# A change to a kernel

A Trainium2 kernel in raw Bass. Each change is traced through the code before it is run; then its result is given, and at the end why.

## The inputs

From the reference program:

~~~python
kernel_name = 'mk_gnn_preln_d4_gnn_r8_eb46f0'
~~~

The reference program's inputs, by name, type and shape:

~~~text
x: float32 [12500, 32]
src: int32 [400000]
dst: int32 [400000]
edge_attr_10: float32 [400000, 10]
edge_attr_3: float32 [400000, 3]
edge_attr_32: float32 [400000, 32]
edge_attr_4: float32 [400000, 4]
edge_attr_8: float32 [400000, 8]
edge_weight: float32 [400000]
L0_gnn_eps: float32 [1]
L1_gnn_W1: float32 [10, 16]
L1_gnn_W2: float32 [16, 896]
L3_gnn_fc_w1: float32 [8, 256]
L3_gnn_fc_w2: float32 [256, 256]
~~~

## The kernel

This version passes the check below. Parts that the changes do not touch are left out, as marked.

~~~python
from contextlib import ExitStack
import concourse.bass as bass
from concourse import mybir
F32 = mybir.dt.float32
BF16 = mybir.dt.bfloat16
I32 = mybir.dt.int32
U8 = mybir.dt.uint8
ALU = mybir.AluOpType
ACT = mybir.ActivationFunctionType
AX = mybir.AxisListType
N, D, E = 12500, 32, 400000
P = 128
T = 5
GE = P * T
# ... lines 15 to 17 left out
UNROLL = 4
# ... lines 19 to 31 left out
MUL1, OUT1, HID1, EMB1 = 16, 8, 16, 10
MUL3, HID3, EMB3 = 8, 256, 8
EMB = {1: EMB1, 3: EMB3}
EMB_ROWS = (EMB1 + EMB3) * T
SPLIT = 3
# ... lines 37 to 42 left out
    def slot(self, n):
        return self.base % n
    def times(self, per, more=0):
        at = per * self.base + more
        return at if self.i is None else self.i * (per * UNROLL) + at
    def turn(self, n):
        at = self.base // n
        return at if self.i is None else self.i * (UNROLL // n) + at
def wait_count(eng, sem, count):
    if isinstance(count, int) and count <= 0:
        return
    eng.wait_ge(sem, count)
# ... lines 55 to 64 left out
def spread(ap, shape, axis):
    return ap.unsqueeze(axis).to_broadcast(shape)
# ... lines 67 to 76 left out
def setup_pass(nc, a):
    with ExitStack() as ctx:
        sem = Sems(nc, "setup")
        sb = lambda name, shape, dt=F32: ctx.enter_context(nc.sbuf_tensor(name, shape, dt))
        zeros = sb("zeros", [P, 2 * D])
        vec = sb("vec", [NP, EJ * 3])
# ... lines 83 to 89 left out
        def _(pool):
# ... lines 91 to 100 left out
            pool.wait_ge(iotas, SPLIT + 2)
# ... lines 102 to 160 left out
        sem = Sems(nc, f"node{layer}")
        sb = lambda name, shape, dt=F32: ctx.enter_context(nc.sbuf_tensor(f"L{layer}_{name}", shape, dt))
# ... lines 163 to 247 left out
def edge_pass(nc, a, layer):
    to_src = layer == 2
    gathers = {0: ["src"], 1: ["src", "dst"], 2: ["dst"], 3: ["src"]}[layer]
    to = "src" if to_src else "dst"
    attrs = {0: ["e32"], 1: ["unit", "weight"], 2: [], 3: ["e4"]}[layer]
    width = {"e32": 32, "unit": 3, "weight": 1, "e4": 4}
    emb = {1: EMB1, 3: EMB3}.get(layer)
    LOADS = 16 * (3 + len(attrs) + bool(emb))
    GATHERED = 16 * T * len(gathers)
    SCATTERED = 16 * T
    STEPS = {0: 9, 1: 14, 2: 6, 3: 10}[layer]
    with ExitStack() as ctx:
        sem = a["sems"][layer]
        sb = lambda name, shape, dt=F32: ctx.enter_context(nc.sbuf_tensor(f"g{layer}_{name}", shape, dt))
        ps = lambda name, shape, dt=F32: ctx.enter_context(nc.psum_tensor(f"g{layer}_{name}", shape, dt))
# ... lines 263 to 274 left out
        before = sb("before", [P, P])
# ... lines 276 to 280 left out
        v, load_used, got_used, same_ready, slot_ready, msg_ready, sum_ready, summed_ready, const, const2, weights_in, weights_ready = (
            sem(n) for n in ("v", "load_used", "got_used", "same_ready", "slot_ready", "msg_ready", "sum_ready", "summed_ready",
# ... lines 283 to 294 left out
        if layer == 1:
# ... lines 296 to 302 left out
            v16 = sb("v16", [P, T, MUL1, 3])
            dots = sb("dots", [P, T, MUL1, 3])
# ... lines 305 to 308 left out
            gate = [sb(f"gate{s}", [P, T, 16]) for s in range(2)]
# ... lines 310 to 313 left out
        if layer == 3:
# ... lines 315 to 320 left out
            dots = sb("dots", [P, T, MUL3, 3])
# ... lines 322 to 334 left out
        def _(sp):
# ... lines 336 to 338 left out
            def load(g):
# ... lines 340 to 345 left out
                for n in ("src", "dst"):
                    sp.dma_start(idx[n][s][:], pick(a[n], at)).then_inc(loaded[s], 16)
                sp.dma_start(row[s][:].rearrange("p t q -> p (t q)"),
                             a[f"{to}_row"][bass.ds(at, 1), :].to_broadcast([P, GE])).then_inc(loaded[s], 16)
                for n in attrs:
                    sp.dma_start(attr[n][s][:].rearrange("p t c -> p (t c)"), pick(a[n], at)).then_inc(loaded[s], 16)
                if emb:
                    sp.dma_start(embt[s][:], pick(a[f"emb{layer}"], at)).then_inc(loaded[s], 16)
# ... lines 354 to 403 left out
        def _(dve):
# ... lines 405 to 431 left out
            def body(g):
# ... lines 433 to 459 left out
                if layer == 0:
                    link(vec.tensor_add(got["src"][s2][:], got["src"][s2][:], attr["e32"][s][:]))
                    vec.tensor_scalar_max(msg[s2][:], got["src"][s2][:], 0.0).then_inc(msg_ready, 1)
                    dve.wait_ge(msg_ready, g.times(1, 1))
# ... lines 464 to 467 left out
                if layer == 1:
# ... lines 469 to 496 left out
                    vec.tensor_scalar_mul(msg[s2][:, :, 8:32], vout[:].rearrange("p t w k -> p t (w k)"), 0.25).then_inc(msg_ready, 1)
                    dve.wait_ge(msg_ready, g.times(1, 1))
                    vec.sem_inc(got_used)
                    vec.sem_inc(load_used)
                if layer == 3:
# ... lines 502 to 525 left out
                    vec.tensor_add(msg[s2][:, :, 8:32].rearrange("p t (w k) -> p t w k", k=3), vout[:],
                                   rv[:].rearrange("p (t k) w -> p t w k", k=3)).then_inc(msg_ready, 1)
                    dve.wait_ge(msg_ready, g.times(1, 1))
# ... lines 529 to 536 left out
        def _(pe):
            def sum_repeats(g):
# ... lines 539 to 542 left out
                else:
                    pe.wait_ge(msg_ready, g.times(1, 1))
# ... lines 545 to 602 left out
        def _(act):
# ... lines 604 to 609 left out
            def body(g):
                s2 = g.slot(2)
                if layer == 1:
                    act.wait_ge(h_mm, g.times(1, 1))
                    wait_count(act, w_mm, g.times(T, -T))
                    nc.scalar.activation(ht[s2][:], p_h[:, 0:GE], ACT.Relu,
                                         scale=0.2 ** 0.5 / 4.0).then_inc(ht_ready, 1)
# ... lines 617 to 619 left out
                    wait_count(act, msg_ready, g.times(1, -1))
                    nc.scalar.activation(gate[s2][:], red[:, :, 0:16], ACT.Tanh, scale=1.0 / 32 ** 0.5).then_inc(gate_ready, 1)
                elif layer == 3:
                    act.wait_ge(h_mm, g.times(1, 1))
                    wait_count(act, w_mm, g.times(1, -1))
                    for k in range(2):
                        last = nc.scalar.activation(ht[s2][:, k, :], p_h[k][:, 0:GE], ACT.Relu,
                                                    scale=0.5 / 16.0 * (1.0 / 128.0) ** 0.5 / (E / N) ** 0.5)
# ... lines 628 to 648 left out
def done(eng, sem, g):
    eng.wait_ge(sem, g.times(1, 1))
def free(eng, sem, g, slots):
    wait_count(eng, sem, g.times(1, 1 - slots))
def arrived(eng, sems, g, adds):
    eng.wait_ge(sems[g.slot(len(sems))], g.turn(len(sems)) * adds + adds)
# ... lines 655 to 657 left out
def window_setup(nc, a):
    with ExitStack() as ctx:
        sem = Sems(nc, "win")
        sb = lambda name, shape, dt=F32: ctx.enter_context(nc.sbuf_tensor(f"win_{name}", shape, dt))
        GP = G // NP
# ... lines 663 to 667 left out
        negrel = sb("negrel", [NP, GP, GE])
# ... lines 669 to 691 left out
        def _(dve):
# ... lines 693 to 700 left out
            vec.tensor_tensor(negrel[:], spread(low[:], [NP, GP, GE], 2), dst[:], ALU.subtract).then_inc(v, 1)
            vec.tensor_tensor(rel_row[:], row[:], spread(low[:], [NP, GP, GE], 2), ALU.subtract).then_inc(v, 1)
# ... lines 703 to 705 left out
def pair_setup(nc, a):
    CHUNKS, BLOCKS = 10, PAIRS // NP // 10
    PIECES = ((0, 2), (2, 4), (4, BLOCKS))
    GATHERED = 16 * BLOCKS
    with ExitStack() as ctx:
        sem = Sems(nc, "pair")
        sb, ps = tensors(nc, ctx, "pair")
# ... lines 713 to 864 left out
def window_sums(nc, a, layer):
    with ExitStack() as ctx:
        sem = a["sems"][layer]
        PARTS, PJ = 4, NJ // 4
# ... lines 869 to 871 left out
        if layer == 1:
            mix = [ctx.enter_context(nc.sbuf_tensor(f"f{layer}_mix{s}", [NP, PJ, 3, 64], F32)) for s in range(2)]
# ... lines 874 to 900 left out
        def _(dve):
# ... lines 902 to 923 left out
            for c in range(PARTS):
# ... lines 925 to 927 left out
                for bank in range(2):
                    j0, j1 = 16 * bank, min(16 * bank + 16, PJ)
                    own = p_part[:, c % 2, bank, 0:(j1 - j0) * D].rearrange("p (j d) -> p j d", d=D)
                    to = sums[:, c * PJ + j0:c * PJ + j1, :]
# ... lines 932 to 936 left out
        sem = a["sems"][layer]
# ... lines 938 to 952 left out
        sem = a["sems"][layer]
# ... lines 954 to 966 left out
class WindowPass:
    def __init__(self, nc, a, layer, sb, p_accs, width=D, hots=2):
        self.nc, self.a, self.width, sem = nc, a, width, a["sems"][layer]
# ... lines 970 to 975 left out
    def one_hot(self, act, g, negrel):
        dist = self.dist[g.slot(2)]
        free(act, self.hot_ready, g, 2)
        for t in range(T):
            last = self.nc.scalar.activation(dist[:, t, :], self.a["row_iota"][:, 0:WIN], ACT.Abs, bias=negrel[:, t:t + 1])
        last.then_inc(self.dist_ready, 1)
        done(act, self.dist_ready, g)
        free(act, self.acc_ready, g, self.hots)
        self.nc.scalar.activation(self.hot[g.slot(self.hots)][:], dist[:], ACT.Relu, scale=-1.0, bias=1.0).then_inc(self.hot_ready, 1)
# ... lines 985 to 993 left out
    def add_window(self, dve, g):
        base = dve.value_load(self.a["base_sb"][0:1, bass.ds(g.times(1), 1)], min_val=0, max_val=N - 1)
        done(dve, self.acc_ready, g)
        free(dve, self.acc_added, g, 1)
        nodes = self.a["acc_t"][0:self.width, bass.ds(base, WIN)]
        self.nc.vector.tensor_add(nodes, nodes, self.p_accs[g.slot(self.accs)]).then_inc(self.acc_added, 1)
class QuarterSums:
    def __init__(self, nc, a, layer, sb, p_mix, p_acc, width):
        self.nc, self.a, self.width, sem = nc, a, width, a["sems"][layer]
# ... lines 1003 to 1008 left out
    def one_hot(self, act, g, negrel):
        dist = self.dist[g.slot(2)]
        free(act, self.hot_ready, g, 2)
        for t in range(T):
            last = self.nc.scalar.activation(dist[:, t, :], self.a["row_iota"][:, 0:WIN], ACT.Abs, bias=negrel[:, t:t + 1])
        last.then_inc(self.dist_ready, 1)
        done(act, self.dist_ready, g)
        free(act, self.mix_ready, g, UNROLL)
        self.nc.scalar.activation(self.hot[g.slot(UNROLL)][:], dist[:], ACT.Relu, scale=-1.0, bias=1.0).then_inc(self.hot_ready, 1)
# ... lines 1018 to 1031 left out
    def add_window(self, dve, g):
        base = dve.value_load(self.a["base_sb"][0:1, bass.ds(g.times(1), 1)], min_val=0, max_val=N - 1)
        done(dve, self.acc_ready, g)
        free(dve, self.acc_added, g, 1)
        nodes = self.a["acc_t"][0:self.width, bass.ds(base, WIN)]
        self.nc.vector.tensor_add(nodes, nodes, self.p_acc).then_inc(self.acc_added, 1)
# ... lines 1038 to 1040 left out
def window_pass_0(nc, a):
    LOADS, GATHERED = 16 * 3, 16 * T
    PIECES = ((0, 2), (2, 4), (4, 5))
    with ExitStack() as ctx:
        sem = a["sems"][0]
        sb, ps = tensors(nc, ctx, "w0")
# ... lines 1047 to 1049 left out
        negrel = [sb(f"negrel{s}", [P, T]) for s in range(UNROLL)]
# ... lines 1051 to 1056 left out
        emb = [sb(f"emb{s}", [EMB_ROWS, P]) for s in range(UNROLL)]
# ... lines 1058 to 1072 left out
        iota_ready, pair_hot_ready, count_mm, count_moved, added, msg_ready, zero_ready, deg_ready, deg_moved, deg_turned, deg_copied, deg_out = (
            sem(n) for n in ("iota_ready", "pair_hot_ready", "count_mm", "count_moved", "added", "msg_ready", "zero_ready",
# ... lines 1075 to 1077 left out
        def _(sp):
            def step(at):
                if g := at(0):
# ... lines 1081 to 1083 left out
                    sp.dma_start(idx[s][:], pick(a["src"], k)).then_inc(idx_in[s], 16)
                    free(sp, msg_ready, g, UNROLL)
                    free(sp, w.hot_ready, g, UNROLL)
                    sp.dma_start(edge[s][:].rearrange("p t d -> p (t d)"), pick(a["e32"], k)).then_inc(loaded[s], 16)
                    sp.dma_start(negrel[s][:], pick(a["negrel"], k)).then_inc(loaded[s], 16)
                    sp.dma_start(pair[s][:], a["pair_cols"][:, bass.ds(g.times(PAIRS_G), PAIRS_G), :]).then_inc(loaded[s], 16)
                    free(sp, emb_left, g, UNROLL)
                    sp.dma_start(emb[s][:], pick(a["emb_pack"], k)).then_inc(emb_in[s], 16)
# ... lines 1092 to 1118 left out
        def _(dve):
# ... lines 1120 to 1122 left out
            def step(at):
                if g := at(1):
# ... lines 1125 to 1129 left out
                    vec.tensor_copy(emb_parts[s][:, 0, :], emb[s][:]).then_inc(emb_high, 1)
# ... lines 1131 to 1134 left out
                    vec.tensor_sub(emb_rest[:], emb[s][:], emb_parts[s][:, 0, :]).then_inc(emb_left, 1)
# ... lines 1136 to 1144 left out
                    vec.tensor_scalar_max(msg[s2][:], rows[s][:], 0.0).then_inc(msg_ready, 1)
# ... lines 1146 to 1204 left out
    vec = nc.vector
# ... lines 1206 to 1211 left out
        last = vec.tensor_copy(w2[:, k, 192:256].rearrange("h (o u) -> h o u", u=8), r[3])
    return last
class StackedEmbedding:
    BLOCKS = ((0, 3, 0), (3, 2, 1), (5, 1, 2))
    def __init__(self, nc, a, layer, sb, columns, depth=None):
        self.nc, self.a, self.layer, sem = nc, a, layer, a["sems"][layer]
# ... lines 1218 to 1220 left out
        self.emb = [sb(f"emb{s}", [self.depth, GE], BF16) for s in range(UNROLL)]
        self.whole, self.rest = sb("w1_whole", [n, columns]), sb("w1_rest", [n, columns])
        self.parts = sb("w1_parts", [n, SPLIT, columns], BF16)
        self.weights = sb("w1", [self.depth, columns], BF16)
        self.whole_in, self.split, self.placed, self.cleared = sem("w1_whole_in"), sem("w1_split"), sem("w1_placed"), sem("w1_cleared")
    def load(self, sp, g, sem):
        table = self.a["emb_parts"][self.layer]
        for first, parts, _ in self.BLOCKS:
            sp.dma_start(self.emb[g.slot(UNROLL)][first * self.rows:(first + parts) * self.rows, :],
                         table[bass.ds(g.times(1), 1), 0:parts, :, :].rearrange("g s e n -> (g s e) n")).then_inc(sem, 16)
    def load_weights(self, sp, source, shape):
        for block in range(6):
            to = self.whole[block * self.rows:(block + 1) * self.rows, :]
            sp.dma_start(to if shape is None else to.rearrange("k (u h) -> k u h", u=shape[1]), source).then_inc(self.whole_in, 16)
        sp.wait_ge(self.split, 4)
        sp.wait_ge(self.cleared, 1)
        for first, parts, part in self.BLOCKS:
            at = slice(first * self.rows, (first + parts) * self.rows)
            sp.dma_start(self.weights[at, :], self.parts[at, part, :]).then_inc(self.placed, 16)
    def split_weights(self, dve):
        vec, parts = self.nc.vector, self.parts
        for tile in self.emb:
            vec.memset(tile[:], 0.0)
        vec.memset(self.weights[:], 0.0).then_inc(self.cleared, 1)
# ... lines 1245 to 1247 left out
        vec.tensor_sub(self.rest[:], self.whole[:], parts[:, 0, :]).then_inc(self.split, 1)
        dve.wait_ge(self.split, 2)
        vec.tensor_copy(parts[:, 1, :], self.rest[:]).then_inc(self.split, 1)
        dve.wait_ge(self.split, 3)
        vec.tensor_sub(parts[:, 2, :], self.rest[:], parts[:, 1, :]).then_inc(self.split, 1)
    def ready(self, pe):
        pe.wait_ge(self.placed, 3 * 16)
def window_pass_3(nc, a):
    LOADS, GATHERED = 16 * 5, 16 * T
    BANKS, WBANKS = ((0, 2), (2, 4), (4, T)), 4
    SCALAR, VECTOR = 8 * 16, 3 * 8 * 9
    MIX = SCALAR + VECTOR
    with ExitStack() as ctx:
        sem = a["sems"][3]
        sb, ps = tensors(nc, ctx, "w3")
# ... lines 1263 to 1269 left out
        hidden = StackedEmbedding(nc, a, 3, sb, HID3)
        negrel = [sb(f"negrel{s}", [P, T]) for s in range(UNROLL)]
# ... lines 1272 to 1275 left out
        ht = [sb(f"ht{s}", [P, 2, GE]) for s in range(UNROLL)]
        x16 = sb("x16", [P, T, 16])
        sv = sb("sv", [P, T, 3, MUL3])
        dots = sb("dots", [P, T, MUL3, 3])
# ... lines 1280 to 1284 left out
        dots_ready, x_ready, w_used, red_ready, msg_ready, h_mm, ht_ready, w_mm, weights_in, weights_ready = (
            sem(n) for n in ("dots_ready", "x_ready", "w_used", "red_ready", "msg_ready", "h_mm", "ht_ready",
# ... lines 1287 to 1289 left out
        def _(sp):
            sp.dma_start(w2_in[:], a["w2_3"]).then_inc(weights_in, 16)
            hidden.load_weights(sp, a["w1_3"], None)
            def step(at):
                if g := at(0):
# ... lines 1295 to 1297 left out
                    sp.dma_start(idx[s][:], pick(a["src"], k)).then_inc(idx_in[s], 16)
                    free(sp, msg_ready, g, UNROLL)
                    free(sp, w.hot_ready, g, UNROLL)
                    sp.dma_start(harm[s][:].rearrange("p t d -> p (t d)"), pick(a["e4"], k)).then_inc(loaded[s], 16)
                    hidden.load(sp, g, loaded[s])
                    sp.dma_start(negrel[s][:], pick(a["negrel"], k)).then_inc(loaded[s], 16)
            pipeline(sp, step)
        @block.gpsimd
        def _(pool):
            def step(at):
                if g := at(0):
                    s = g.slot(UNROLL)
                    free(pool, msg_ready, g, UNROLL)
                    pool.nop(nofuse=True)
                    arrived(pool, idx_in, g, 16)
# ... lines 1313 to 1318 left out
        def _(dve):
            vec = nc.vector
            hidden.split_weights(dve)
            dve.wait_ge(weights_in, 16)
            load_weights_3(nc, w2_in, w2).then_inc(weights_ready, 1)
            def factors(g):
                gs, sh = rows[g.slot(UNROLL)], harm[g.slot(UNROLL)]
                arrived(dve, loaded, g, LOADS)
                arrived(dve, gathered, g, GATHERED)
                free(dve, msg_ready, g, 1)
                v8 = gs[:, :, 8:32].rearrange("p t (u k) -> p t u k", k=3)
                vec.tensor_mul(dots[:], v8, spread(sh[:, :, 1:4], [P, T, 8, 3], 2)).then_inc(dots_ready, 1)
                vec.tensor_mul(x16[:, :, 0:8], gs[:, :, 0:8], sh[:, :, 0:1].to_broadcast([P, T, 8]))
                vec.tensor_mul(sv[:].rearrange("p t k u -> p t u k"), v8, sh[:, :, 0:1].unsqueeze(3).to_broadcast([P, T, 8, 3]))
                done(dve, dots_ready, g)
                vec.tensor_reduce(x16[:, :, 8:16], dots[:], AX.X, ALU.add).then_inc(x_ready, 1)
                done(dve, x_ready, g)
                free(dve, w.mix_ready, g, 2)
            def products(g, b):
                gs, to = rows[g.slot(UNROLL)], mix[g.slot(2)]
# ... lines 1339 to 1341 left out
                vec.tensor_mul(to[:, t0:t1, 0:SCALAR].rearrange("p t (w u) -> p t w u", u=16),
# ... lines 1343 to 1345 left out
                for t in range(t0, t1):
                    last = vec.tensor_mul(to[:, t, SCALAR:MIX].rearrange("p (k w u) -> p k w u", k=3, u=9)[:, :, :, 0:8],
# ... lines 1348 to 1357 left out
            def step(at):
# ... lines 1359 to 1368 left out
                if g := at(3):
                    w.add_window(dve, g)
                if g := at(2):
                    done(dve, red_ready, g)
                    vec.tensor_mul(mix[g.slot(2)][:, :, SCALAR:MIX].rearrange("p t (k w u) -> p t w k u", k=3, u=9)[:, :, :, :, 8],
                                   spread(rt[:], [P, T, 8, 3], 3), spread(harm[g.slot(UNROLL)][:, :, 1:4], [P, T, 8, 3], 2)).then_inc(msg_ready, 1)
            pipeline(dve, step)
        @block.scalar
        def _(act):
            def step(at):
                if g := at(1):
                    wait_count(act, w_mm, g.times(len(BANKS), len(BANKS) * (1 - UNROLL)))
                    for b, (t0, t1) in enumerate(BANKS):
                        act.wait_ge(h_mm, g.times(len(BANKS), b + 1))
                        nc.scalar.activation(ht[g.slot(UNROLL)][:, :, t0 * P:t1 * P], p_h[b], ACT.Relu,
                                             scale=0.5 / 16.0 * (1.0 / 128.0) ** 0.5 / (E / N) ** 0.5).then_inc(ht_ready, 1)
                if g := at(2):
                    arrived(act, loaded, g, LOADS)
                    w.one_hot(act, g, negrel[g.slot(UNROLL)])
            pipeline(act, step)
        @block.tensor
        def _(pe):
# ... lines 1391 to 1401 left out
            hidden.ready(pe)
            def step(at):
                if g := at(1):
                    s = g.slot(UNROLL)
                    arrived(pe, loaded, g, LOADS)
                    for b, (t0, t1) in enumerate(BANKS):
                        wait_count(pe, ht_ready, g.times(len(BANKS), b + 1 - len(BANKS)))
                        for k in range(2):
                            last = nc.tensor.matmul(p_h[b][:, k, :], hidden.weights[:, k * P:(k + 1) * P], hidden.emb[s][:, t0 * P:t1 * P],
# ... lines 1411 to 1414 left out
                if g := at(3):
                    done(pe, msg_ready, g)
# ... lines 1417 to 1423 left out
class WindowGather:
    def __init__(self, nc, a, layer, sb, ps, p_rows=None):
        self.nc, self.a, self.layer, sem = nc, a, layer, a["sems"][layer]
        self.rel_row = [sb(f"rel_row{s}", [SPLIT * WIN, GE], BF16) for s in range(UNROLL)]
        self.nodes = [sb(f"nodes{s}", [SPLIT * WIN, D], BF16) for s in range(UNROLL)]
        self.hot = [sb(f"hot_t{s}", [SPLIT * WIN, GE], BF16) for s in range(2)]
        self.p_rows = ps("p_rows", [P, T, D])[:] if p_rows is None else p_rows
        self.hot_ready, self.rows_ready = sem("hot_t_ready"), sem("rows_ready")
    def load(self, sp, g, sem):
        s, k = g.slot(UNROLL), g.times(1)
        sp.nop(nofuse=True)
        base = sp.value_load(self.a["base_sb"][0:1, bass.ds(k, 1)], min_val=0, max_val=N - 1)
        sp.dma_start(self.rel_row[s][:], self.a["rel_row"][bass.ds(k, 1), :].to_broadcast([SPLIT * WIN, GE])).then_inc(sem, 16)
        for part in range(SPLIT):
            sp.dma_start(self.nodes[s][part * WIN:(part + 1) * WIN, :],
                         self.a["split"][self.layer][bass.ds(base, WIN), part * D:(part + 1) * D]).then_inc(sem, 16)
    def one_hot(self, dve, g):
        free(dve, self.rows_ready, g, 2)
        self.nc.vector.tensor_scalar(self.hot[g.slot(2)][:], self.rel_row[g.slot(UNROLL)][:], self.a["node_iota"][:, 0:1], None,
                                     ALU.is_equal).then_inc(self.hot_ready, 1)
# ... lines 1444 to 1450 left out
def window_pass_1(nc, a):
    LOADS_A, LOADS_B, GATHERED = 16 * 7, 16 * 3, 16 * T
    SGT, G_ROWS, T_AT, QUAD, WIDE = 24, 16, 16, 32, 64
    ENDS, OWN = 16, 9 + 27
    MIX, SLOT = 8 * OWN, 8 + OWN
    with ExitStack() as ctx:
        sem = a["sems"][1]
        sb, ps = tensors(nc, ctx, "w1")
# ... lines 1459 to 1461 left out
        wg = WindowGather(nc, a, 1, sb, ps, p_rows)
        p_wv = ps("p_wv", [P, 1024])
        p_ends = p_wv[:, 0:T * P].rearrange("p (t w c) -> p t w c", w=8, c=ENDS)
        p_out = p_wv[:, T * P:T * (P + WIDE)].rearrange("p (t o) -> p t o", o=WIDE)
        p_sgt = ps("p_sgt", [P, 4 * P])
        p_he = ps("p_he", [P, 1024])
        p_xt = p_he[0:SPLIT * 32, :]
        p_xe = [ps(f"p_xe{s}", [P, 512]) for s in range(2)]
# ... lines 1470 to 1475 stand in the diff
        x32 = [sb(f"x32{s}", [P, T, 32]) for s in range(2)]
        v16 = [sb(f"v16{s}", [P, T, MUL1, 3]) for s in range(UNROLL)]
        dots = [sb(f"dots{s}", [P, T, MUL1, 3]) for s in range(2)]
        xs = [sb(f"xs{s}", [P, T, SPLIT, 32], BF16) for s in range(2)]
        rest = [sb(f"rest{s}", [P, T, 32]) for s in range(2)]
        xt = [sb(f"xt{s}", [P, GE], BF16) for s in range(2)]
        he = [sb(f"he{s}", [P, GE]) for s in range(UNROLL)]
        prod = [sb(f"prod{s}", [P, 4, P]) for s in range(2)]
# ... lines 1484 to 1490 stand in the diff
        w2_in = sb("w2_in", [HID1, 7, MUL1, OUT1])
        w2_uh = sb("w2_uh", [P, 2, 7, OUT1])
        wc = sb("wc", [P, 4, QUAD])
        vec_w = sb("vec_w", [HID1, MUL1, OUT1])
        vec_w2 = sb("vec_w2", [HID1, MUL1, OUT1])
        wv = sb("wv", [P, P])
# ... lines 1497 to 1502 stand in the diff
        gathered = [sem(f"gathered{s}") for s in range(UNROLL)]
        (he_mm, he_ready, src_copied, dst_copied, dots_ready, q_ready, high_ready, rest_ready, mid_ready, low_ready,
         xt_mm, xt_ready, xe_ready, prod_ready, sgt_tile, wv_ready, wv_used, sgt_first, sgt_last, out_ready, bent_ready, along_ready,
         gate_ready, gated_ready, gate_copied, msg_ready, weights_in, vec_w_ready, vec_w2_ready, weights_ready, picks, cleared) = (
            sem(n) for n in ("he_mm", "he_ready", "src_copied", "dst_copied", "dots_ready", "q_ready", "high_ready",
                             "rest_ready", "mid_ready", "low_ready", "xt_mm", "xt_ready", "xe_ready", "prod_ready", "sgt_tile",
                             "wv_ready", "wv_used", "sgt_first", "sgt_last", "out_ready", "bent_ready", "along_ready", "gate_ready",
                             "gated_ready", "gate_copied", "msg_ready", "weights_in", "vec_w_ready", "vec_w2_ready", "weights_ready",
# ... lines 1511 to 1513 left out
        def _(sp):
            sp.dma_start(w2_in[:], a["w2_1"]).then_inc(weights_in, 16)
            sp.dma_start(w2_uh[:], a["w2_uh"]).then_inc(weights_in, 16)
            shape = [EMB1, 8, HID1]
            hidden.load_weights(sp, spread(a["w1_1"], shape, 1), shape)
            def step(at):
                if g := at(0):
                    s, k = g.slot(UNROLL), g.times(1)
# ... lines 1522 to 1527 stand in the diff
                    hidden.load(sp, g, loaded_a[s])
                if g := at(1):
                    s, k = g.slot(UNROLL), g.times(1)
                    free(sp, msg_ready, g, UNROLL)
                    free(sp, w.hot_ready, g, UNROLL)
                    sp.dma_start(unit[s][:].rearrange("p t c -> p (t c)"), pick(a["unit"], k)).then_inc(loaded_b[s], 16)
                    sp.dma_start(weight[s][:], pick(a["weight"], k)).then_inc(loaded_b[s], 16)
                    sp.dma_start(negrel[s][:], pick(a["negrel"], k)).then_inc(loaded_b[s], 16)
            pipeline(sp, step)
        @block.gpsimd
        def _(pool):
            pool.memset(pick_f[:], 0.0).then_inc(picks, 1)
            for b in range(4):
                for part in range(SPLIT):
                    pool.wait_ge(picks, b * SPLIT + part + 1)
# ... lines 1543 to 1545 left out
            def step(at):
                if g := at(0):
                    s, k = g.slot(UNROLL), g.times(1)
                    free(pool, src_copied, g, UNROLL)
                    pool.nop(nofuse=True)
                    arrived(pool, idx_in, g, 16)
                    pool.nop(nofuse=True)
# ... lines 1553 to 1564 stand in the diff
            vec = nc.vector
            hidden.split_weights(dve)
            dve.wait_ge(weights_in, 32)
            for half in range(2):
                for o, (i_x, i_q) in enumerate(((0, 1), (2, 3))):
                    vec.tensor_copy(wc[:, half, 8 * o:8 * o + 8], w2_uh[:, half, i_x, :])
# ... lines 1571 to 1575 left out
            for z in xt:
                vec.memset(z[SPLIT * 32:P, :], 0.0)
# ... lines 1578 to 1581 left out
            vec.tensor_copy(ident_b[:], a["ident"][:])
            vec.tensor_scalar_mul(vec_w[:], w2_in[:, 6, :, :], -0.25 * (1.5 ** 0.5) / 3.0).then_inc(vec_w_ready, 1)
            vec.tensor_scalar_mul(vec_w2[:], w2_in[:, 5, :, :], 0.25 * 3.0 ** -0.5).then_inc(vec_w2_ready, 1)
            dve.wait_ge(picks, 4 * SPLIT + 1)
            vec.memset(pick_b[SPLIT * 32:P, :, :], 0.0)
            vec.tensor_copy(pick_b[0:SPLIT * 32, :, :], pick_f[:])
# ... lines 1588 to 1594 left out
            def tile_products(g, t):
                b = (g.base * T + t) % 2
                dve.wait_ge(xe_ready, g.times(T, t + 1))
                wait_count(dve, sgt_tile, g.times(T, t - 1))
                vec.tensor_mul(prod[b][:], p_xe[b][:].rearrange("p (i e) -> p i e", e=P),
                               spread(he[g.slot(UNROLL)][:, t * P:(t + 1) * P], [P, 4, P], 1)).then_inc(prod_ready, 1)
            def gates(g):
                s2 = g.slot(2)
                done(dve, bent_ready, g)
# ... lines 1604 to 1615 stand in the diff
            def vector_products(g, k0, k1):
                s, to = g.slot(UNROLL), mix[g.slot(2)]
                done(dve, wv_used, g)
                for k in range(k0, k1):
                    vec.tensor_mul(to[:, :, :, 17 + 9 * k:25 + 9 * k], to[:, :, :, 0:8], spread(v16[s][:, :, 0:8, k], [P, T, 8, 8], 2))
# ... lines 1621 to 1627 stand in the diff
                done(dve, w.mix_ready, g)
                free(dve, w.acc_ready, g, 2)
                vec.tensor_copy(held[:, 0:72].rearrange("p (w c) -> p w c", c=9), p_mix[:, :, 0:9])
                vec.tensor_reduce(held[:, 72:MSG1].rearrange("p (w k) -> p w k", k=3), p_mix[:, :, 9:OWN].rearrange("p w (k u) -> p w k u", u=9),
                                  AX.X, ALU.add).then_inc(w.held_ready, 1)
# ... lines 1633 to 1669 stand in the diff
                    fold(g)
                if g := at(3):
                    tile_products(g, 4)
            pipeline(dve, step)
        @block.scalar
        def _(act):
            def activate(g, t0, t1):
                act.wait_ge(sgt_tile, g.times(T, t1))
                at, n = t0 % 4 * P, (t1 - t0) * P
                nc.scalar.copy(sgt[g.slot(2)][:, t0 * P:t1 * P], p_sgt[:, at:at + n]).then_inc(sgt_last if t1 == T else sgt_first, 1)
# ... lines 1680 to 1692 stand in the diff
                    free(act, gate_ready, g, 2)
                    nc.scalar.activation(bent[s2][:], p_out[:, :, 0:G_ROWS], ACT.Tanh, scale=1.0 / 32 ** 0.5).then_inc(bent_ready, 1)
                    free(act, gated_ready, g, 2)
                    nc.scalar.copy(along[s2][:], p_out[:, :, T_AT:SGT]).then_inc(along_ready, 1)
                if g := at(1):
                    s, s2 = g.slot(UNROLL), g.slot(2)
                    done(act, wg.rows_ready, g)
                    free(act, low_ready, g, 2)
                    free(act, dots_ready, g, UNROLL)
# ... lines 1702 to 1710 stand in the diff
                    free(act, low_ready, g, 2)
# ... lines 1712 to 1733 stand in the diff
            def expand(g, t):
                b = (g.base * T + t) % 2
                wait_count(pe, prod_ready, g.times(T, t - 1))
                for i in range(4):
                    last = nc.tensor.matmul(p_xe[b][:, i * P:(i + 1) * P], pick_b[:, i, :], xt[g.slot(2)][:, t * P:(t + 1) * P],
                                            start=True, stop=True)
                last.then_inc(xe_ready, 1)
            def vector_weights(g):
# ... lines 1742 to 1744 left out
                for t in range(T):
                    last = nc.tensor.matmul(p_wv[:, t * P:(t + 1) * P], he[g.slot(UNROLL)][:, t * P:(t + 1) * P], wv[:], start=True, stop=True)
                last.then_inc(wv_ready, 1)
            def tile(g, t):
                return mix[g.slot(2)][:, t, :, 8:SLOT]
            def quarter(g, q):
                return slice(2 * OWN * q, 2 * OWN * (q + 1)), mix[g.slot(2)][:, 4, 2 * q:2 * q + 2, 8:SLOT]
            def contract(g, t):
                b = (g.base * T + t) % 2
                pe.wait_ge(prod_ready, g.times(T, t + 1))
# ... lines 1755 to 1763 left out
            hidden.ready(pe)
            def step(at):
                if g := at(3):
                    done(pe, xt_ready, g)
                    done(pe, he_ready, g)
# ... lines 1769 to 1779 left out
                    for t in range(T):
                        last = nc.tensor.matmul(p_out[:, t, :], sgt[g.slot(2)][:, t * P:(t + 1) * P], stack[:],
                                                start=True, stop=True)
                    last.then_inc(out_ready, 1)
                if g := at(3):
# ... lines 1785 to 1805 stand in the diff
                    pe.wait_ge(dst_copied, g.times(1, 5) if at(1) else G)
                    w.sum_edges(pe, g, lambda t: tile(g, t), lambda q: quarter(g, q))
                if g := at(3):
# ... lines 1809 to 1822 stand in the diff
    HI_Q = SRC_HI // QUARTERS
    WIDTH = HI_Q * SRC_LO
    BANK = WIDTH // BANKS
    CHUNKS = (N + P - 1) // P
    DVE_BANKS, ACT_BANKS, POOL_BANKS = (0, 3), (3, 6), (6, BANKS)
    with ExitStack() as ctx:
        sem = a["sems"][2]
        sb, ps = tensors(nc, ctx, "d2")
# ... lines 1831 to 1868 left out
        def widen(eng, copy, k, n, banks, wide):
# ... lines 1870 to 1873 left out
            copy(rows[k % SLOTS][0:n, at], small[k % LOADS][0:n, at]).then_inc(wide, 1)
        def take(eng, copy, q, b0, b1, taken):
            eng.wait_ge(rows_used, (q + 1) * CHUNKS)
            for b in range(b0, b1):
                last = copy(sums[:, q * HI_Q + 2 * b:q * HI_Q + 2 * b + 2, :], p_sum[:, b, 0:BANK].rearrange("d (h l) -> d h l", l=SRC_LO))
# ... lines 1879 to 1884 left out
        def _(act):
            for k, q, c, n in chunks():
                widen(act, nc.scalar.copy, k, n, ACT_BANKS, wide_act)
                if c == 1 and q > 0:
                    take(act, nc.scalar.copy, q - 1, 0, BANKS // 2, taken_act)
            take(act, nc.scalar.copy, QUARTERS - 1, 0, BANKS // 2, taken_act)
# ... lines 1891 to 1897 left out
def pick(table, at):
    return table[bass.ds(at, 1), :, :].rearrange("g p c -> (g p) c")
def build(nc, x, src, dst, ends, src_row, dst_row, emb10, vec3, e32, e4, emb8, emb_pack, weight, eps, w1_1, w2_1, w2_uh, w1_3, w2_3, out):
# ... lines 1901 to 1910 left out
    a.update({
# ... lines 1912 to 1914 left out
        "emb_parts": {layer: dram(f"emb_parts{layer}", (G, SPLIT, rows, GE), BF16) for layer, rows in EMB.items()},
        "negrel": dram("negrel", (G, P, T)), "rel_row": dram("rel_row", (G, GE), BF16),
        "base": dram("base", (G, 1), I32), "span": dram("span", (G, 1)),
    })
    unit = dram("unit", (E, 3))
    a["unit"] = unit.rearrange("(p e) c -> p (e c)", p=NP)
    with ExitStack() as ctx:
        held = {
            "x_sb": ([NP, NJ * D], F32), "h_sb": ([NP, NJ * D], F32), "sums_sb": ([NP, NJ * D], F32), "norm_sb": ([NP, NJ], F32),
            "acc_t": ([3 * D, COLS], F32), "widest": ([1, 1], F32), "base_sb": ([1, G], I32), "flag_sb": ([1, 1], I32),
            "row_iota": ([P, P], F32), "node_iota": ([SPLIT * WIN, 1], F32), "trash": ([P, 1], F32), "before": ([P, P], F32), "ident": ([P, P], F32),
# ... lines 1926 to 1933 left out
        a["unit"] = unit.rearrange("(g p t) c -> g p (t c)", p=P, t=T)
# ... lines 1935 to 1947 left out
def kernel(x, src, dst, edge_attr_10, edge_attr_3, edge_attr_32, edge_attr_4, edge_attr_8, edge_weight,
# ... lines 1949 to 1953 left out
    def columns(z):
        return c(np.asarray(z).reshape(G, P, T, -1).transpose(0, 3, 2, 1).reshape(G, -1, GE))
    arrays = {
# ... lines 1957 to 1960 left out
        "src_row": columns(src).reshape(G, GE),
        "dst_row": columns(dst).reshape(G, GE),
# ... lines 1963 to 1971 left out
        "w2_1": c(np.asarray(L1_gnn_W2).reshape(HID1, 7, MUL1, OUT1)),
# ... lines 1973 to 1982 left out
~~~

## The check

Each version is built for the chip and then run in the instruction-level simulator with its race detector on. The run must end, and the outputs must be finite and agree with the reference within bounds. A version can fail by a data race, a semaphore race, a deadlock, NaN or inf, wrong values, a read of memory that it has not written, or a refusal by the build. The simulator fills memory that was never written with NaN and refuses most reads of bytes that still belong to an earlier tile. The race detector takes semaphore waits and drains, with what follows from them, as order. Queue order serves between TensorE's matmuls and transposes, except in the row-tile case below; on another engine it does not order a compute instruction's write after an earlier compute instruction's read, whatever the distance. It also counts as data races, when nothing orders them, two engines on one PSUM bank and 32-partition quadrant, reads included; two matmuls from different row tiles of one tiling mode into one bank and quadrant; and two Pool instructions in which different Q7 cores both read or both write the same 16 partitions, the cores being counted from each operand's start partition. A wait on an engine's compute instruction covers its earlier compute instructions. Most reads of SBUF or PSUM bytes last written under another tensor's name are refused, padding included.

## Change 1, to the kernel above

~~~diff
--- before.py
+++ after.py
@@ -1470,6 +1470,7 @@
         idx = [sb(f"idx{s}", [P, T], I32) for s in range(UNROLL)]
         hidden = StackedEmbedding(nc, a, 1, sb, P, P)
         unit = [sb(f"unit{s}", [P, T, 3]) for s in range(UNROLL)]
+        ahead = [sb(f"ahead{s}", [P, T, 3]) for s in range(UNROLL)]
         weight = [sb(f"weight{s}", [P, T]) for s in range(UNROLL)]
         negrel = [sb(f"negrel{s}", [P, T]) for s in range(UNROLL)]
         rows = [sb(f"rows{s}", [P, T, D]) for s in range(UNROLL)]
@@ -1484,7 +1485,7 @@
         sgt = [sb(f"sgt{s}", [P, GE]) for s in range(2)]
         bent = [sb(f"bent{s}", [P, T, G_ROWS]) for s in range(2)]
         along = [sb(f"along{s}", [P, T, 8]) for s in range(2)]
-        gated = sb("gated", [P, T, 8])
+        gated = [sb(f"gated{s}", [P, T, 8]) for s in range(2)]
         stack = sb("stack", [P, WIDE])
         gate = [sb(f"gate{s}", [P, T, 16]) for s in range(2)]
         mix = [sb(f"mix{s}", [P, T, 8, SLOT]) for s in range(2)]
@@ -1497,6 +1498,7 @@
         ident_b = sb("ident_b", [P, P], BF16)
         pick_f = sb("pick_f", [SPLIT * 32, 4, P])
         pick_b = sb("pick_b", [P, 4, P], BF16)
+        ahead_in = [sem(f"ahead_in{s}") for s in range(UNROLL)]
         idx_in = [sem(f"idx_in{s}") for s in range(UNROLL)]
         loaded_a = [sem(f"loaded_a{s}") for s in range(UNROLL)]
         loaded_b = [sem(f"loaded_b{s}") for s in range(UNROLL)]
@@ -1522,6 +1524,8 @@
                     fetched(sp, gathered, g, GATHERED, UNROLL)
                     sp.nop(nofuse=True)
                     sp.dma_start(idx[s][:], pick(a["src"], k)).then_inc(idx_in[s], 16)
+                    free(sp, dots_ready, g, UNROLL)
+                    sp.dma_start(ahead[s][:].rearrange("p t c -> p (t c)"), pick(a["unit"], k)).then_inc(ahead_in[s], 16)
                     free(sp, wg.rows_ready, g, UNROLL)
                     free(sp, he_mm, g, UNROLL)
                     wg.load(sp, g, loaded_a[s])
@@ -1553,12 +1557,12 @@
                     gather_rows(pool, a["table"][1], idx[s], rows[s], gathered[s])
                 if g := at(1):
                     s, s2 = g.slot(UNROLL), g.slot(2)
-                    arrived(pool, loaded_b, g, LOADS_B)
+                    arrived(pool, ahead_in, g, 16)
                     done(pool, src_copied, g)
                     done(pool, dst_copied, g)
                     free(pool, q_ready, g, 2)
                     wait_count(pool, prod_ready, g.times(T, 4 - 2 * T))
-                    nc.gpsimd.tensor_mul(dots[s2][:], v16[s][:], spread(unit[s][:], [P, T, MUL1, 3], 2)).then_inc(dots_ready, 1)
+                    nc.gpsimd.tensor_mul(dots[s2][:], v16[s][:], spread(ahead[s][:], [P, T, MUL1, 3], 2)).then_inc(dots_ready, 1)
             pipeline(pool, step)
         @block.vector
         def _(dve):
@@ -1604,12 +1608,15 @@
                 free(dve, gate_copied, g, 2)
                 vec.scalar_tensor_tensor(gate[s2][:], bent[s2][:], TANH_GAIN, spread(weight[g.slot(UNROLL)][:], [P, T, 16], 2),
                                          ALU.mult, ALU.mult).then_inc(gate_ready, 1)
-            def gated_weights(g):
+            def gated_part(g):
                 s2 = g.slot(2)
                 done(dve, along_ready, g)
                 done(dve, gate_ready, g)
-                free(dve, msg_ready, g, 1)
-                vec.tensor_mul(gated[:], along[s2][:], gate[s2][:, :, 8:16]).then_inc(gated_ready, 1)
+                free(dve, msg_ready, g, 2)
+                vec.tensor_mul(gated[s2][:], along[s2][:], gate[s2][:, :, 8:16]).then_inc(gated_ready, 1)
+            def gated_weights(g):
+                s2 = g.slot(2)
+                done(dve, gated_ready, g)
                 done(dve, wv_ready, g)
                 free(dve, w.mix_ready, g, 2)
                 vec.tensor_mul(mix[s2][:, :, :, 0:ENDS], p_ends, spread(gate[s2][:, :, 8:16], [P, T, 8, ENDS], 3)).then_inc(wv_used, 1)
@@ -1621,7 +1628,7 @@
             def along_products(g):
                 s, to = g.slot(UNROLL), mix[g.slot(2)]
                 done(dve, gated_ready, g)
-                vec.tensor_mul(to[:, :, :, 17:SLOT].rearrange("p t w (k u) -> p t w k u", u=9)[:, :, :, :, 8], spread(gated[:], [P, T, 8, 3], 3),
+                vec.tensor_mul(to[:, :, :, 17:SLOT].rearrange("p t w (k u) -> p t w k u", u=9)[:, :, :, :, 8], spread(gated[g.slot(2)][:], [P, T, 8, 3], 3),
                                spread(unit[s][:], [P, T, 8, 3], 2)).then_inc(msg_ready, 1)
             def fold(g):
                 held, p_mix = w.held[g.slot(2)], w.p_mix.rearrange("p (w c) -> p w c", c=OWN)
@@ -1633,37 +1640,39 @@
             def step(at):
                 if g := at(5):
                     gated_weights(g)
-                if g := at(1):
-                    arrived(dve, loaded_a, g, LOADS_A)
-                    wg.one_hot(dve, g)
-                if g := at(3):
-                    tile_products(g, 0)
-                if g := at(5):
-                    vector_products(g, 0, 1)
-                if g := at(6):
-                    w.add_window(dve, g)
                 if g := at(2):
                     done(dve, dots_ready, g)
                     free(dve, low_ready, g, 2)
                     vec.tensor_reduce(x32[g.slot(2)][:, :, 16:32], dots[g.slot(2)][:], AX.X, ALU.add).then_inc(q_ready, 1)
+                if g := at(6):
+                    w.add_window(dve, g)
+                if g := at(3):
+                    tile_products(g, 0)
+                if g := at(2):
+                    s2 = g.slot(2)
+                    done(dve, high_ready, g)
+                    free(dve, low_ready, g, 2)
+                    vec.tensor_sub(rest[s2][:], x32[s2][:], xs[s2][:, :, 0, :]).then_inc(rest_ready, 1)
+                if g := at(1):
+                    arrived(dve, loaded_a, g, LOADS_A)
+                    wg.one_hot(dve, g)
+                if g := at(5):
+                    vector_products(g, 0, 1)
+                if g := at(2):
+                    s2 = g.slot(2)
+                    done(dve, mid_ready, g)
+                    vec.tensor_sub(xs[s2][:, :, 2, :], rest[s2][:], xs[s2][:, :, 1, :]).then_inc(low_ready, 1)
                 if g := at(3):
                     tile_products(g, 1)
                 if g := at(5):
                     vector_products(g, 1, 3)
                     along_products(g)
-                if g := at(2):
-                    s2 = g.slot(2)
-                    done(dve, high_ready, g)
-                    free(dve, low_ready, g, 2)
-                    vec.tensor_sub(rest[s2][:], x32[s2][:], xs[s2][:, :, 0, :]).then_inc(rest_ready, 1)
+                if g := at(4):
+                    gates(g)
                 if g := at(3):
                     tile_products(g, 2)
                 if g := at(4):
-                    gates(g)
-                if g := at(2):
-                    s2 = g.slot(2)
-                    done(dve, mid_ready, g)
-                    vec.tensor_sub(xs[s2][:, :, 2, :], rest[s2][:], xs[s2][:, :, 1, :]).then_inc(low_ready, 1)
+                    gated_part(g)
                 if g := at(3):
                     tile_products(g, 3)
                 if g := at(5):
@@ -1680,13 +1689,13 @@
             def step(at):
                 if g := at(4):
                     activate(g, 4, T)
-                    arrived(act, loaded_b, g, LOADS_B)
-                    w.one_hot(act, g, negrel[g.slot(UNROLL)])
                 if g := at(2):
                     s2 = g.slot(2)
                     done(act, q_ready, g)
                     free(act, xt_mm, g, 2)
                     nc.scalar.copy(xs[s2][:, :, 0, :], x32[s2][:]).then_inc(high_ready, 1)
+                    done(act, rest_ready, g)
+                    nc.scalar.copy(xs[s2][:, :, 1, :], rest[s2][:]).then_inc(mid_ready, 1)
                 if g := at(4):
                     s2 = g.slot(2)
                     done(act, out_ready, g)
@@ -1702,9 +1711,12 @@
                     nc.scalar.copy(x32[s2][:, :, 8:16], p_rows[:, :, 0:8])
                     nc.scalar.copy(v16[s][:, :, 8:16, :].rearrange("p t u k -> p t (u k)"), p_rows[:, :, 8:32]).then_inc(dst_copied, 1)
                 if g := at(2):
-                    s2 = g.slot(2)
-                    done(act, rest_ready, g)
-                    nc.scalar.copy(xs[s2][:, :, 1, :], rest[s2][:]).then_inc(mid_ready, 1)
+                    done(act, xt_mm, g)
+                    wait_count(act, xe_ready, g.times(T, -T))
+                    nc.scalar.copy(xt[g.slot(2)][0:SPLIT * 32, :], p_xt[:, 0:GE]).then_inc(xt_ready, 1)
+                if g := at(4):
+                    arrived(act, loaded_b, g, LOADS_B)
+                    w.one_hot(act, g, negrel[g.slot(UNROLL)])
                 if g := at(1):
                     s, s2 = g.slot(UNROLL), g.slot(2)
                     arrived(act, gathered, g, GATHERED)
@@ -1712,22 +1724,19 @@
                     free(act, msg_ready, g, UNROLL)
                     nc.scalar.copy(x32[s2][:, :, 0:8], rows[s][:, :, 0:8])
                     nc.scalar.copy(v16[s][:, :, 0:8, :].rearrange("p t u k -> p t (u k)"), rows[s][:, :, 8:32]).then_inc(src_copied, 1)
-                    done(act, he_mm, g)
-                    wait_count(act, prod_ready, g.times(T, T - T * UNROLL))
-                    free(act, wv_ready, g, UNROLL)
-                    nc.scalar.activation(he[s][:], p_he[:, 0:GE], ACT.Relu, scale=0.2 ** 0.5 / 4.0).then_inc(he_ready, 1)
                 if g := at(4):
                     s2 = g.slot(2)
                     done(act, gate_ready, g)
                     free(act, w.mix_ready, g, 2)
                     nc.scalar.copy(mix[s2][:, :, :, 16], gate[s2][:, :, 0:8]).then_inc(gate_copied, 1)
+                if g := at(1):
+                    done(act, he_mm, g)
+                    wait_count(act, prod_ready, g.times(T, T - T * UNROLL))
+                    free(act, wv_ready, g, UNROLL)
+                    nc.scalar.activation(he[g.slot(UNROLL)][:], p_he[:, 0:GE], ACT.Relu, scale=0.2 ** 0.5 / 4.0).then_inc(he_ready, 1)
                 if g := at(3):
                     free(act, out_ready, g, 2)
                     activate(g, 0, 4)
-                if g := at(2):
-                    done(act, xt_mm, g)
-                    wait_count(act, xe_ready, g.times(T, -T))
-                    nc.scalar.copy(xt[g.slot(2)][0:SPLIT * 32, :], p_xt[:, 0:GE]).then_inc(xt_ready, 1)
             pipeline(act, step)
         @block.tensor
         def _(pe):
@@ -1785,21 +1794,30 @@
                     contract(g, 0)
                     expand(g, 2)
                 if g := at(1):
-                    s = g.slot(UNROLL)
                     arrived(pe, loaded_a, g, LOADS_A)
                     free(pe, w.acc_added, g, 5)
                     free(pe, dst_copied, g, 1)
                     wg.product(pe, g)
-                    free(pe, he_ready, g, 1)
-                    free(pe, xt_ready, g, 2)
-                    for c0, c1 in ((0, 512), (512, GE)):
-                        last = nc.tensor.matmul(p_he[:, c0:c1], hidden.weights[:], hidden.emb[s][:, c0:c1], start=True, stop=True)
-                    last.then_inc(he_mm, 1)
+                if g := at(2):
+                    done(pe, low_ready, g)
+                    free(pe, xt_ready, g, 1)
+                    done(pe, he_ready, g)
+                    for e in range(T):
+                        last = nc.tensor.matmul(p_xt[:, e * P:(e + 1) * P], xs[g.slot(2)][:, e, :, :].rearrange("p s i -> p (s i)"),
+                                                ident_b[:], start=True, stop=True)
+                    last.then_inc(xt_mm, 1)
                 if g := at(3):
                     contract(g, 1)
                     expand(g, 3)
                 if g := at(4):
                     vector_weights(g)
+                if g := at(1):
+                    s = g.slot(UNROLL)
+                    free(pe, xt_ready, g, 1)
+                    free(pe, he_ready, g, 1)
+                    for c0, c1 in ((0, 512), (512, GE)):
+                        last = nc.tensor.matmul(p_he[:, c0:c1], hidden.weights[:], hidden.emb[s][:, c0:c1], start=True, stop=True)
+                    last.then_inc(he_mm, 1)
                 if g := at(5):
                     done(pe, msg_ready, g)
                     done(pe, gate_copied, g)
@@ -1809,14 +1827,6 @@
                     contract(g, 2)
                     expand(g, 4)
                     contract(g, 3)
-                if g := at(2):
-                    done(pe, low_ready, g)
-                    free(pe, xt_ready, g, 1)
-                    pe.wait_ge(he_ready, g.times(1, 2 if at(1) else 1))
-                    for e in range(T):
-                        last = nc.tensor.matmul(p_xt[:, e * P:(e + 1) * P], xs[g.slot(2)][:, e, :, :].rearrange("p s i -> p (s i)"),
-                                                ident_b[:], start=True, stop=True)
-                    last.then_inc(xt_mm, 1)
             pipeline(pe, step)
 def dense_pass_2(nc, a):
     QUARTERS, LOADS, SLOTS, BANKS = 4, 8, 4, 8
~~~

### Trace

1. Hunks in diff order.
- `ahead[s]`: four SBUF tensors of [P,5,3] F32, 60 bytes each.
- `gated`: one buffer of 160 bytes becomes two.
- `ahead_in[s]`: four new semaphores.
- SP at(0): after `idx`, waits `free(sp, dots_ready, g, UNROLL)` and loads `unit` rows into `ahead[s]`.
- Pool at(1): `arrived(pool, loaded_b, g, LOADS_B)` becomes `arrived(pool, ahead_in, g, 16)`, and `dots` is computed from `ahead`.
- DVE: `gated_weights` is split. `gated_part` runs at stage 4 with `free(dve, msg_ready, g, 2)`; `gated_weights` waits `gated_ready`.
- `along_products` reads `gated[g.slot(2)]`.
- DVE step: stage order is rearranged.
- ACT step: `arrived(loaded_b)` with `w.one_hot` moves from before `bent` to after the `xt` copy. The `mid` copy moves up, the `xt` copy moves up and the `he` copy moves down.
- PE step: the `p_xt` matmuls move to before the `p_he` matmuls, and the waits change.

2. Space and legality. Growth is 4·60 + 160 = 400 bytes per partition before padding. The total cannot be formed from the printed lines. `ahead` is SBUF, so the Pool multiply has no PSUM operand. Whether four more semaphores fit is not shown in the printed lines.

3. `ahead` reuse. Group 4 writes `ahead[0]` after `free(sp, dots_ready, g, 4)`, that is dots_ready >= 1, so the Pool read for group 0 has completed. Group 0 needs no wait. Pool reads `ahead[s]` after `ahead_in[s]` reaches 16·(turn+1), with one DMA per turn. The next increment of `ahead_in[s]` comes only after dots_ready for the earlier turn, which follows the Pool wait. No mixed increments arise.

4. `gated`. For g=7, `gated_part` waits msg_ready >= 6, so `along_products(5)`, the last reader of `gated[1]`, is complete. `along_products(7)` waits gated_ready >= 8. `gated_weights(7)` waits gated_ready >= 8, whose instruction was issued after a wait on gate_ready >= 8, so `gate[1]` is visible too. The lost `free(msg_ready, g, 1)` does not expose `mix[1]`: `free(dve, w.mix_ready, g, 2)` covers PE's reads for group 5, and PE waited on msg_ready before them. ACT's rewrite of `along[s2]` still waits `free(act, gated_ready, g, 2)`.

5. PSUM `p_he`/`p_xt`, two banks shared by name. In trip i the order on PE is `p_xt` for i-2, then `p_he` for i-1. The first waits `done(pe, he_ready, g)`, he_ready >= i-1, so ACT has read `p_he` of group i-2, the last one written. The second waits `free(pe, xt_ready, g, 1)` with g=i-1, xt_ready >= i-1, so ACT has read `p_xt` of i-2. For i=10: he_ready >= 9, then xt_ready >= 9. PE queue order serves between the two matmul sets. These banks are safe.

6. Does the new order deadlock? In trip i, ACT starts with sgt_tile for group i-4, whose prod 4 was made in the previous trip (the `contract(g, 4)` line is left out). DVE reduces i-2, ACT gives `high`, DVE `rest` needs that, and ACT `mid` needs `rest`. DVE's `tile_products(g, 0)` needs expansion 0; the lines around its issue are left out but unchanged. DVE `one_hot` precedes `low`, so PE's product precedes `p_xt`, matching. ACT's `xt` copy precedes its gate wait; DVE's `gates` needs `bent`, already issued. ACT's `he` copy needs he_mm, issued by PE after `vector_weights`. `activate(g, 0, 4)` is last and needs `contract(g, 3)`. SP at(1) waits msg_ready of i-5, made by DVE in trip i, and nothing in trip i needs that load. No cycle appears.

7. Who now orders `loaded_b`? Three DMAs fill `unit[s]`, `weight[s]`, `negrel[s]`. Before the change Pool waited for all 48 before `dots`, and DVE waited `dots_ready`. ACT also waited before `bent`, and DVE waited `bent_ready`. Both routes reached `gates`. After the change the only remaining wait is ACT's `arrived(act, loaded_b, g, LOADS_B)`.

8. Reader `negrel`: `w.one_hot` directly follows that wait. Reader `unit`: `along_products(g)` runs at trip g+5. Earlier in that DVE trip `done(dve, high_ready, g)` meets an ACT copy issued in trip g+5, after ACT's `loaded_b` wait of trip g+4. This read is ordered.

9. Reader `weight`: `gates(g)` at DVE trip g+4 reads `spread(weight[g.slot(UNROLL)][:], ...)`. Take g=0, trip 4. SP issues the `weight[0]` DMA in trip 1. DVE's waits up to `gates(0)` in trip 4 are: group 2 `dots_ready`, `high_ready`, `mid_ready`; group 1 `xe_ready`; group 3 `loaded_a`; and `bent_ready >= 1`. ACT's trip 4 is `activate(0,4,T)`, high, mid, `bent(0)`, along, dst copies, xt copy, and only then `arrived(act, loaded_b, 0, 48)`. `bent(0)` therefore precedes the wait.

10. Could another chain carry it? Pool no longer waits on `loaded_b`. ACT's trip-3 wait has no stage-4 group for g=0; in a middle trip, g=9 at trip 13, the trip-12 wait was for group 8 on `loaded_b[0]`, while group 9 uses `loaded_b[1]`. PE's printed waits feeding `xe_ready(·, 1)` do not follow ACT's trip g+4 one-hot: `one_hot` comes after the `xt` copy, which needs `xt_mm` and an older `xe_ready`. `gates` itself waits `bent_ready` and `free(dve, gate_copied, g, 2)`, the latter for group g-2. None reaches group g's load.

11. Could later DMAs on SP's queue stand in? `idx_in` and `ahead_in` of later groups are issued after `weight[0]` and are waited on. The Trainium skill's page on DMA bandwidth and descriptors says completion is not FIFO per issuing engine, and that only the DMA's own full completion semaphore shows that its data has landed. Queue position alone does not order this DMA write before the DVE read, and the check counts semaphore waits.

12. Weighing. In simulated time the load is three trips old, so the bytes probably are there and values would be right, with no NaN. The missing edge, DMA write of `weight[s]` against the DVE read in `gates`, exists in every group. Groups 4 and later overwrite older weights the same way. It is a data race by the happens-before rule. The forecast is that the race detector reports it; the remaining doubt is how it orders DMAs of one queue.

Verdict before the run: it fails with a data race (chance of passing: 15 in 100).

### Result

The version failed with a data race.

~~~text
RaceCondition: Single-core race (core 0)
READ(w1_weight3) without proper synchronization with prior op WRITE(w1_weight3) that updates edge1_loaded_b3 to 7472, but this READ only waited on edge1_loaded_b3 >= 7440 since its last clear or decrement (4992 increments before that are not counted). The prior op is SDMA packets on HWDGE queue of SP (qSPDynamicHW) engines 0,1,2,3,4,5,6,7,8,9,10,11,12,13,14,15 (#11922 on engine 0).
Prior Instruction I-5990 :  SP DMACopy out=[dt.float32@w1_weight3_set:[[5, 128], [1, 5]], R64[SP_bcreg0_lo:SP_bcreg0_hi]] in=[dt.float32@weight_set:R[SP_tmp_5872][[5, 128], [1, 5]], R64[SP_bcreg0_lo:SP_bcreg0_hi]] queue=qSPDynamicHW mode=Copy oob_is_err=True cce_op=AluOpType.bypass single_packet=False ant_dge_precooked=True  update:S[edge1_loaded_b3]+=16
Current Instruction I-7623 : DVE TensorScalarPtr wait:S[edge1_gate_copied]>=622 out=[dt.float32@w1_gate1_set:[[80, 128], [1, 80]]] in=[dt.float32@w1_bent1_set:[[80, 128], [1, 80]], 1.593, dt.float32@w1_weight3_set:[[5, 128], [1, 5], [0, 16]]] op0=AluOpType.mult reverse0=False op1=AluOpType.mult reverse1=False apply_transpose=False is_tensor_scalar_addr=False is_scalar_tensor_tensor=True is_tensor_tensor_scan=False negate_second_output=False  update:S[edge1_gate_ready]++1
~~~

## Trying a fix

Step 9 found it: `gates(623)` (`gate_copied` >= 622) reads `weight[3]`, whose DMA, second of the turn's three, takes `loaded_b3` from 7440 to 7472, while the DVE has only 7440 behind it. A repair owes DVE group 623's full count, 7488, before the read.

~~~diff
--- before.py
+++ after.py
@@ -1605,4 +1605,5 @@
             def gates(g):
                 s2 = g.slot(2)
+                arrived(dve, loaded_b, g, LOADS_B)
                 done(dve, bent_ready, g)
                 free(dve, gate_copied, g, 2)
~~~

The DVE now waits for all 48 increments of its group's turn before reading `weight`, and this also covers `unit` in `along_products`. The next turn's increments follow `msg_ready` of this group, hence the wait, so no semaphore race arises. SP issues the load at trip g+1 and needs nothing from `gates(g)`, so no cycle is added. No space is used. A second fault in the last trips could still show, but none is seen. Chance of passing: 88 in 100.

The patched version passed the check.

The run confirms that DVE's own full-count wait clears the report and that no second fault shows; the patched version was not run on a chip. It cures the fault, and keeps `ahead`, both `gated` buffers and the new order. "takes `loaded_b3` from 7440 to 7472" credits one DMA with 32: the message names 7472 as the total it reaches, and `weight` adds 16 after `unit`'s 16.

## Why change 1 failed

The deciding rule is the one on the Trainium skill's DMA page: data has landed only at a full completion count that covers it. In the passing kernel both Pool's wait before `dots` and ACT's wait before `bent` gave `gates` that count, through `dots_ready` and `bent_ready`. On a chip nothing orders this read either: a late load would give group 619's weights (not run).

The trace in hindsight. The forecast was right. Steps 7 and 9 decided it: ACT's wait is the only one left and `bent` precedes it.

Step 11, "only the DMA's own full completion semaphore", is false: by the skill's DMA page a semaphore increment lands after every earlier write of that SDMA engine, so a later DMA's full count also covers earlier writes on the engines it uses. So step 12's "exists in every group" fails: for g=0, group 2's `ahead` load follows `weight[0]` and reaches DVE by `dots_ready`. Step 10's "None reaches group g's load" fails the same way. Step 9's list of DVE's waits is also incomplete: `tile_products` waits on `sgt_tile` too, and `wg.one_hot` on `rows_ready`. SP issues group 623's `weight` in trip 624, after the last `ahead` load, group 624's, so no such cover is left for it.

Step 8, "This read is ordered", rests on `high_ready` for group g+3. For g=623 that is 626, beyond the last group, 624. No printed wait replaces it before `along_products`; the patched version's wait covers `unit` too.

Steps 2 and 6 leaned on left-out lines; the passing run shows that the space sufficed and that no deadlock arose.

To carry over. When a semaphore wait is moved or removed in a software pipeline, list every buffer that its loads fill and trace each reader's chain for the last groups too, where the later groups' loads and waits that covered it no longer exist.
